# A change to a kernel

A Trainium2 kernel in Tile. Each change is traced through the code before it is run; then its result is given, and at the end why.

## The kernel

This version passes the check below.

~~~python
from contextlib import ExitStack
import concourse.bass as bass
import concourse.tile as tile
from concourse import mybir
from concourse._compat import with_exitstack
from concourse.bass import ts
from concourse.masks import make_identity
F32 = mybir.dt.float32
BF16 = mybir.dt.bfloat16
AF = mybir.ActivationFunctionType
ALU = mybir.AluOpType
AX = mybir.AxisListType
P = 128
GROUP = 512
BPG = GROUP // P
BAND = 8
QBLK = 16
AHEAD = 2
EPS = 1e-5
SIXTH = 1.0 / 6.0
@with_exitstack
def preln_xpos_retention_fp4_ffn_kernel(
    ctx: ExitStack,
    tc: tile.TileContext,
    x: bass.AP,
    w_q: bass.AP,
    w_k: bass.AP,
    w_v: bass.AP,
    w_gate: bass.AP,
    w_up: bass.AP,
    w_down: bass.AP,
    rope: bass.AP,
    decay: bass.AP,
    out: bass.AP,
):
    nc = tc.nc
    B, L, H = x.shape
    F = w_gate.shape[0]
    HC = H // P
    NB = L // P
    NG = L // GROUP
    FH = F // 2
    FC = -(-F // P)
    WR = 88
    WC = F // WR
    cpool = ctx.enter_context(tc.tile_pool(name="consts", bufs=1))
    act_p = ctx.enter_context(tc.tile_pool(name="acts", bufs=4))
    prob_p = ctx.enter_context(tc.tile_pool(name="probs", bufs=2))
    ffn_p = ctx.enter_context(tc.tile_pool(name="ffn", bufs=2))
    small = ctx.enter_context(tc.tile_pool(name="small", bufs=4))
    ps_s = ctx.enter_context(tc.tile_pool(name="ps_s", bufs=2, space=bass.MemoryType.PSUM))
    ps_t = ctx.enter_context(tc.tile_pool(name="ps_t", bufs=2, space=bass.MemoryType.PSUM))
    ps_m = ctx.enter_context(tc.tile_pool(name="ps_m", bufs=2, space=bass.MemoryType.PSUM))
    x_tiles = {}
    def load_x(b, g):
        if b >= B:
            return
        t = act_p.tile([P, BPG, H], F32, tag="x", bufs=5, name=f"x_{b}_{g}")
        nc.sync.dma_start(
            t, x[b, g * GROUP : (g + 1) * GROUP, :].rearrange("(c p) d -> p c d", p=P)
        )
        x_tiles[b, g] = t
    load_x(0, 0)
    ident = cpool.tile([P, P], F32, name="ident")
    make_identity(nc, ident)
    neg_half = cpool.tile([P, BPG], F32, name="neg_half")
    nc.gpsimd.memset(neg_half, -0.5)
    w_pair = {}
    for name, src in (("q", w_q), ("k", w_k)):
        raw = prob_p.tile([P, L], F32, tag="p", name=f"w{name}_raw")[:, : HC * H]
        raw = raw.rearrange("p (c d) -> p c d", c=HC)
        nc.sync.dma_start(raw, src.rearrange("(c p) d -> p c d", p=P))
        t = cpool.tile([P, HC, 2, H // 2], F32, name=f"w{name}_pair")
        for half in range(2):
            nc.vector.tensor_copy(t[:, :, half, :], raw[:, :, half::2])
        w_pair[name] = t
    wv_sb = cpool.tile([P, HC, H], F32, name="wv_sb")
    nc.sync.dma_start(wv_sb, w_v.rearrange("(c p) d -> p c d", p=P))
    rope_sb = cpool.tile([P, 4, L], F32, name="rope_sb")
    for g in range(NG):
        nc.sync.dma_start(
            rope_sb[:, :, ts(g, GROUP)],
            rope[:, :, g * GROUP : (g + 1) * GROUP].rearrange("t p l -> p t l"),
        )
        if g + 1 < NG:
            load_x(0, g + 1)
    decay_sb = cpool.tile([P, 2 * BAND + 1, P], F32, name="decay_sb")
    nc.sync.dma_start(decay_sb, decay)
    wg_t = cpool.tile([P, HC, F], F32, name="wg_t")
    wu_t = cpool.tile([P, HC, F], F32, name="wu_t")
    wd_t = cpool.tile([P, FC, H], F32, name="wd_t")
    def layernorm_scale(mv, n, name):
        r = small.tile([P, BPG], F32, tag="rstd", name=f"rstd_{name}")
        nc.vector.tensor_scalar(r[:, :n], mv[:, :n, 1], EPS, None, ALU.add)
        nc.gpsimd.tensor_tensor(r[:, :n], r[:, :n], neg_half[:, :n], ALU.pow)
        return r
    def fp4_normalize(t, rows, n, name):
        nb = n // QBLK
        v = t[:rows, :n]
        v3 = v.rearrange("p (k e) -> p k e", e=QBLK)
        amax = small.tile([P, F // QBLK], F32, tag="amax", bufs=2, name=f"amax_{name}")[:rows, :nb]
        y = small.tile([P, F // QBLK], F32, tag="sixth", bufs=2, name=f"sixth_{name}")[:rows, :nb]
        res = small.tile([P, F // QBLK], F32, tag="res", bufs=2, name=f"res_{name}")[:rows, :nb]
        scale = small.tile([P, F // QBLK], F32, tag="scale", name=f"scale_{name}")[:rows, :nb]
        inv = small.tile([P, F // QBLK], F32, tag="inv", bufs=2, name=f"inv_{name}")[:rows, :nb]
        nc.vector.tensor_reduce(amax, v3, AX.X, ALU.max, apply_absolute_value=True)
        nc.vector.tensor_scalar(y, amax, SIXTH, None, ALU.mult)
        nc.vector.scalar_tensor_tensor(res, y, -4.0, amax, ALU.mult, ALU.add)
        nc.vector.scalar_tensor_tensor(res, y, -2.0, res, ALU.mult, ALU.add)
        nc.vector.scalar_tensor_tensor(scale, res, SIXTH, y, ALU.mult, ALU.add)
        nc.vector.tensor_scalar(scale, scale, 1e-12, None, ALU.max)
        nc.vector.reciprocal(inv, scale)
        nc.gpsimd.tensor_tensor(
            v3, v3, inv.unsqueeze(2).broadcast_to([rows, nb, QBLK]), ALU.mult
        )
        mag = ffn_p.tile([P, F], F32, tag="mag", name=f"mag_{name}")[:rows, :n]
        sgn = ffn_p.tile([P, F], BF16, tag="sgn", name=f"sgn_{name}")[:rows, :n]
        nc.scalar.activation(mag, v, AF.Abs)
        nc.scalar.activation(sgn, v, AF.Sign)
        return v3, mag, sgn, scale, name
    def fp4_round(v3, mag, sgn, scale, name):
        rows, nb, _ = v3.shape
        n = nb * QBLK
        lo = ffn_p.tile([P, F], BF16, tag="lo", bufs=1, name=f"lo_{name}")[:rows, :n]
        hi = ffn_p.tile([P, F], BF16, tag="hi", name=f"hi_{name}")[:rows, :n]
        nc.vector.tensor_scalar(hi, mag, 5.0, 2.0, ALU.is_gt, ALU.mult)
        for mid in (3.5, 2.5):
            nc.vector.scalar_tensor_tensor(hi, mag, mid, hi, ALU.is_gt, ALU.add)
        nc.vector.tensor_scalar(lo, mag, 1.75, None, ALU.is_gt)
        for mid in (1.25, 0.75, 0.25):
            nc.vector.scalar_tensor_tensor(lo, mag, mid, lo, ALU.is_gt, ALU.add)
        nc.vector.scalar_tensor_tensor(hi, lo, 0.5, hi, ALU.mult, ALU.add)
        nc.gpsimd.tensor_tensor(hi, hi, sgn, ALU.mult)
        nc.gpsimd.tensor_tensor(
            v3,
            hi.rearrange("p (k e) -> p k e", e=QBLK),
            scale.unsqueeze(2).broadcast_to([rows, nb, QBLK]),
            ALU.mult,
        )
    def ffn_weights():
        for name, src, dst in (("g", w_gate, wg_t), ("u", w_up, wu_t)):
            raw = prob_p.tile([P, L], F32, tag="p", name=f"w{name}_rows")
            nc.sync.dma_start(
                raw[:WR, : WC * H].rearrange("p (c k) -> p c k", c=WC),
                src.rearrange("(c p) k -> p c k", p=WR),
            )
            for c2 in range(WC // 2):
                fp4_round(*fp4_normalize(raw[:, c2 * 2 * H : (c2 + 1) * 2 * H], WR, 2 * H, f"w{name}{c2}"))
                pt = ps_t.tile([P, 512], F32, tag="t", name=f"pt_w{name}{c2}")
                for kc in range(HC):
                    for j in range(2):
                        nc.tensor.transpose(
                            pt[:, (kc * 2 + j) * WR : (kc * 2 + j + 1) * WR],
                            raw[:WR, (c2 * 2 + j) * H + kc * P : (c2 * 2 + j) * H + (kc + 1) * P],
                            ident[:WR, :WR],
                        )
                nc.scalar.copy(
                    dst[:, :, c2 * 2 * WR : (c2 + 1) * 2 * WR],
                    pt[:, : HC * 2 * WR].rearrange("p (k r) -> p k r", k=HC),
                )
        raw = prob_p.tile([P, L], F32, tag="p", name="wd_rows")
        nc.sync.dma_start(
            raw[:, : HC * F].rearrange("p (c k) -> p c k", c=HC),
            w_down.rearrange("(c p) k -> p c k", p=P),
        )
        for c in range(HC):
            fp4_round(*fp4_normalize(raw[:, c * F : (c + 1) * F], P, F, f"wd{c}"))
        for fc in range(FC):
            w = min(P, F - fc * P)
            pt = ps_t.tile([P, 512], F32, tag="t", name=f"pt_wd{fc}")
            for c in range(HC):
                nc.tensor.transpose(
                    pt[:w, ts(c, P)], raw[:, c * F + fc * P : c * F + fc * P + w], ident
                )
            nc.scalar.copy(wd_t[:w, fc, :], pt[:w, :H])
    qt, kt, vt = {}, {}, {}
    def project(b, g):
        xt = x_tiles[b, g]
        mv = small.tile([P, BPG, 2], F32, tag="mv4", bufs=2, name=f"mv_{b}_{g}")
        for c in range(BPG):
            st = small.tile([P, 6], F32, tag="st", name=f"st_{b}_{g}_{c}")
            nc.vector.bn_stats(st, xt[:, c, :])
            nc.vector.bn_aggr(mv[:, c, :], st)
        rstd = layernorm_scale(mv, BPG, f"a{b}_{g}")
        xn_t = act_p.tile([P, HC, GROUP], F32, tag="xn_t", bufs=2, name=f"xnt_{b}_{g}")
        for c2 in range(BPG // 2):
            pt = ps_t.tile([P, HC, 2, P], F32, tag="t", name=f"pt_x_{b}_{g}_{c2}")
            for j in range(2):
                c = c2 * 2 + j
                xn = ffn_p.tile([P, H], F32, tag="xn", bufs=1, name=f"xn_{b}_{g}_{c}")
                nc.vector.tensor_scalar(
                    xn, xt[:, c, :], mv[:, c, 0:1], rstd[:, c : c + 1], ALU.subtract, ALU.mult
                )
                for hc in range(HC):
                    nc.tensor.transpose(pt[:, hc, j, :], xn[:, ts(hc, P)], ident)
            nc.scalar.copy(
                xn_t[:, :, c2 * 2 * P : (c2 + 1) * 2 * P], pt.rearrange("p h j t -> p h (j t)")
            )
        for name, dst, row in (("q", qt, 0), ("k", kt, 2)):
            cos = rope_sb[:, row, ts(g, GROUP)]
            sin = rope_sb[:, row + 1, ts(g, GROUP)]
            pp = ps_s.tile([P, 2, GROUP], F32, tag="s", name=f"pp_{name}_{b}_{g}")
            for half in range(2):
                for hc in range(HC):
                    nc.tensor.matmul(
                        pp[:, half, :],
                        w_pair[name][:, hc, half, :],
                        xn_t[:, hc, :],
                        start=(hc == 0),
                        stop=(hc == HC - 1),
                    )
            t = act_p.tile([P, 2, GROUP], F32, tag=f"{name}t", name=f"{name}t_{b}_{g}")
            for half, (op, other) in enumerate(((ALU.subtract, 1), (ALU.add, 0))):
                rot = act_p.tile([P, GROUP], F32, tag="rot", bufs=2, name=f"rot_{name}{half}_{b}_{g}")
                nc.vector.tensor_tensor(t[:, half, :], pp[:, half, :], cos, ALU.mult)
                nc.vector.tensor_tensor(rot, pp[:, other, :], sin, ALU.mult)
                nc.gpsimd.tensor_tensor(t[:, half, :], t[:, half, :], rot, op)
            dst[b, g] = t
        v = act_p.tile([P, BPG, H], F32, tag="vt", name=f"v_{b}_{g}")
        for c2 in range(BPG // 2):
            pv = ps_m.tile([P, 2, H], F32, tag="m", name=f"pv_{b}_{g}_{c2}")
            for j in range(2):
                for hc in range(HC):
                    nc.tensor.matmul(
                        pv[:, j, :],
                        xn_t[:, hc, ts(c2 * 2 + j, P)],
                        wv_sb[:, hc, :],
                        start=(hc == 0),
                        stop=(hc == HC - 1),
                    )
            nc.scalar.copy(v[:, c2 * 2 : (c2 + 1) * 2, :], pv)
        vt[b, g] = v
    raw_scores, prob = {}, {}
    def scores(n):
        b, i = divmod(n, NB)
        q = qt[b, i // BPG]
        pss = []
        m2 = small.tile([P, 2], F32, tag="m2", name=f"m2_{n}")
        for half in range(2):
            ps = ps_s.tile([P, 2, GROUP], F32, tag="s", name=f"s_{n}_{half}")
            for dc in range(2):
                for j in range(2):
                    nc.tensor.matmul(
                        ps[:, j, :],
                        q[:, dc, ts(i % BPG, P)],
                        kt[b, half * 2 + j][:, dc, :],
                        start=(dc == 0),
                        stop=(dc == 1),
                    )
            nc.vector.tensor_reduce(m2[:, half : half + 1], ps, AX.XY, ALU.max)
            pss.append(ps)
        nmax = small.tile([P, 1], F32, tag="nmax", name=f"nmax_{n}")
        nc.vector.tensor_reduce(nmax, m2, AX.X, ALU.max, negate=True)
        raw_scores[n] = (pss, nmax)
    def exponentials(n):
        pss, nmax = raw_scores.pop(n)
        pr = prob_p.tile([P, L], F32, tag="p", name=f"p_{n}")
        sums = small.tile([P, 2], F32, tag="sums", name=f"sums_{n}")
        for half in range(2):
            nc.scalar.activation(
                pr[:, half * 2 * GROUP : (half + 1) * 2 * GROUP],
                pss[half].rearrange("p j k -> p (j k)"),
                AF.Exp,
                bias=nmax,
                accum_out=sums[:, half : half + 1],
            )
        prob[n] = (pr, sums)
    mid = {}
    turned = {}
    def chunks_of(n):
        i = n % NB
        lo, hi = max(0, i - BAND), min(NB - 1, i + BAND)
        return [range(j, min(j + BPG, hi + 1)) for j in range(lo, hi + 1, BPG)]
    def turn_p(n, c):
        chunks, pr = chunks_of(n), prob[n][0]
        if c >= len(chunks):
            return
        pt = ps_t.tile([P, BPG, P], F32, tag="t", name=f"pt_p_{n}_{c}")
        for j, k in enumerate(chunks[c]):
            nc.tensor.transpose(pt[:, j, :], pr[:, ts(k, P)], ident)
        p_t = prob_p.tile([P, BPG, P], F32, tag="p_t", bufs=4, name=f"p_t_{n}_{c}")
        d0, w = chunks[c][0] - n % NB + BAND, len(chunks[c])
        nc.vector.tensor_tensor(
            p_t[:, :w, :], pt[:, :w, :], decay_sb[:, d0 : d0 + w, :], ALU.mult
        )
        turned[n, c] = p_t
    def attend(n):
        b, i = divmod(n, NB)
        chunks = chunks_of(n)
        po = ps_m.tile([P, H], F32, tag="m", name=f"o_{n}")
        for c, keys in enumerate(chunks):
            turn_p(n, c + AHEAD)
            p_t = turned.pop((n, c))
            for j, k in enumerate(keys):
                nc.tensor.matmul(
                    po,
                    p_t[:, j, :],
                    vt[b, k // BPG][:, k % BPG, :],
                    start=(k == chunks[0][0]),
                    stop=(k == chunks[-1][-1]),
                )
        _, sums = prob.pop(n)
        rs = small.tile([P, 1], F32, tag="rs", name=f"rs_{n}")
        nc.vector.tensor_tensor(rs, sums[:, 0:1], sums[:, 1:2], ALU.add)
        nc.vector.reciprocal(rs, rs)
        x1 = ffn_p.tile([P, H], F32, tag="x1", bufs=4, name=f"x1_{n}")
        nc.vector.scalar_tensor_tensor(
            x1, po, rs, x_tiles[b, i // BPG][:, i % BPG, :], ALU.mult, ALU.add
        )
        st = small.tile([P, 6], F32, tag="st", name=f"st2_{n}")
        mv = small.tile([P, 1, 2], F32, tag="mv1", bufs=2, name=f"mv2_{n}")
        nc.vector.bn_stats(st, x1)
        nc.vector.bn_aggr(mv[:, 0, :], st)
        rstd = layernorm_scale(mv, 1, f"f{n}")
        xq = ffn_p.tile([P, H], F32, tag="xq", name=f"xq_{n}")
        nc.vector.tensor_scalar(xq, x1, mv[:, 0, 0:1], rstd[:, 0:1], ALU.subtract, ALU.mult)
        mid[n] = (x1, xq)
        return fp4_normalize(xq, P, H, f"x{n}")
    hid = {}
    def turn_xq(n):
        x1, xq = mid.pop(n)
        pt = ps_t.tile([P, HC, P], F32, tag="t", name=f"pt_xq_{n}")
        for hc in range(HC):
            nc.tensor.transpose(pt[:, hc, :], xq[:, ts(hc, P)], ident)
        xq_t = ffn_p.tile([P, HC, P], F32, tag="xq_t", bufs=1, name=f"xq_t_{n}")
        nc.scalar.copy(xq_t, pt)
        mid[n] = (x1, xq_t)
    def gate_up(n):
        x1, xq_t = mid.pop(n)
        pss = []
        for what, w in (("gate", wg_t), ("up", wu_t)):
            ps = ps_s.tile([P, 2, GROUP], F32, tag="s", name=f"{what}_{n}")
            for hc in range(HC):
                for half in range(2):
                    nc.tensor.matmul(
                        ps[:, half, :FH],
                        xq_t[:, hc, :],
                        w[:, hc, ts(half, FH)],
                        start=(hc == 0),
                        stop=(hc == HC - 1),
                    )
            pss.append(ps[:, :, :FH])
        sl = ffn_p.tile([P, 2, FH], F32, tag="silu", bufs=1, name=f"silu_{n}")
        nc.scalar.activation(sl, pss[0], AF.Silu)
        h = ffn_p.tile([P, F], F32, tag="h", name=f"h_{n}")
        nc.vector.tensor_tensor(h.rearrange("p (j f) -> p j f", j=2), pss[1], sl, ALU.mult)
        hid[n] = (x1, h)
        return fp4_normalize(h, P, F, f"h{n}")
    def turn_h(n):
        x1, h = hid.pop(n)
        h_t = ffn_p.tile([P, FC, P], F32, tag="h_t", bufs=1, name=f"h_t_{n}")
        for f0 in range(0, FC, 4):
            nf = min(4, FC - f0)
            pt = ps_t.tile([P, 4, P], F32, tag="t", name=f"pt_h_{n}_{f0}")
            full = 0
            for j in range(nf):
                w = min(P, F - (f0 + j) * P)
                full += w == P
                nc.tensor.transpose(
                    pt[:w, j, :], h[:, (f0 + j) * P : (f0 + j) * P + w], ident
                )
            nc.scalar.copy(h_t[:, f0 : f0 + full, :], pt[:, :full, :])
            if full < nf:
                w = F - (FC - 1) * P
                nc.scalar.copy(h_t[:w, FC - 1, :], pt[:w, nf - 1, :])
        hid[n] = (x1, h_t)
    def down(n):
        b, i = divmod(n, NB)
        x1, h_t = hid.pop(n)
        pd = ps_m.tile([P, H], F32, tag="m", name=f"d_{n}")
        for fc in range(FC):
            w = min(P, F - fc * P)
            nc.tensor.matmul(
                pd, h_t[:w, fc, :], wd_t[:w, fc, :], start=(fc == 0), stop=(fc == FC - 1)
            )
        o = ffn_p.tile([P, H], F32, tag="o", name=f"out_{n}")
        nc.vector.tensor_tensor(o, pd, x1, ALU.add)
        nc.sync.dma_start(out[b, ts(i, P), :], o)
    total = B * NB
    def feed_forward(n, more, halves):
        if 0 <= n - 3 < total:
            turn_h(n - 3)
        if 0 <= n - 2 < total:
            halves.append(gate_up(n - 2))
        more(1)
        for half in halves:
            fp4_round(*half)
        more(2)
        if 0 <= n - 3 < total:
            down(n - 3)
        more(3)
    for n in range(total + 3):
        b, i = divmod(n, NB)
        if n < total and i == 0:
            if n:
                for c in range(AHEAD):
                    turn_p(n - 1, c)
                turn_xq(n - 2)
            halves = [attend(n - 1)] if n else []
            project(b, 0)
            feed_forward(n, lambda g: project(b, g), halves)
            load_x(b + 1, 0)
            scores(n)
            exponentials(n)
            if n == 0:
                ffn_weights()
            continue
        if n - 1 < total:
            for c in range(AHEAD):
                turn_p(n - 1, c)
        if n < total:
            scores(n)
        if 0 <= n - 2 < total:
            turn_xq(n - 2)
        if n < total:
            exponentials(n)
        halves = []
        if n - 1 < total:
            halves.append(attend(n - 1))
            bp, ip = divmod(n - 1, NB)
            if ip % BPG == BPG - 1 and ip // BPG + 1 < NG:
                load_x(bp + 1, ip // BPG + 1)
        feed_forward(n, lambda g: None, halves)
def _rope_tables(np, L, D):
    f4 = np.float32
    half = D // 2
    at = np.arange(L, dtype=f4)
    base = ((np.arange(0, D, 2, dtype=f4) + f4(0.4 * D)) / f4(1.4 * D)).astype(np.float64)
    power = (at / f4(512.0)).astype(np.float64)
    scale = (base[:, None] ** power[None, :]).astype(f4)
    expo = (np.arange(half, dtype=f4) / f4(half)).astype(np.float64)
    inv_freq = f4(1.0) / (10000.0**expo).astype(f4)
    angle = (inv_freq[:, None] * at[None, :]).astype(np.float64)
    cos, sin = np.cos(angle).astype(f4), np.sin(angle).astype(f4)
    inverse = f4(1.0) / scale
    return np.ascontiguousarray(np.stack([cos * scale, sin * scale, cos * inverse, sin * inverse]))
def _decay_blocks(np):
    at = np.arange(P)
    away = np.arange(-BAND, BAND + 1) * P
    d = np.abs(away[None, :, None] + at[:, None, None] - at[None, None, :])
    return (np.float64(np.float32(0.9)) ** d).astype(np.float32)
_INS = [
    "L0_attn_X", "L0_attn_W_Q", "L0_attn_W_K", "L0_attn_W_V",
    "L0_ffn_w_gate", "L0_ffn_w_up", "L0_ffn_w_down",
]
def kernel(**inputs):
    import numpy as _np
    import concourse.bacc as _bacc
    from concourse.bass_utils import run_bass_kernel_spmd as _run
    nc = _bacc.Bacc("TRN2", target_bir_lowering=False, num_devices=1)
    given = {name: _np.ascontiguousarray(inputs[name]) for name in _INS}
    shape = given["L0_attn_X"].shape
    given["rope"] = _rope_tables(_np, shape[1], shape[2])
    given["decay"] = _decay_blocks(_np)
    arrays, args = {}, []
    for name, a in given.items():
        arrays[f"in_{name}_dram"] = a
        args.append(
            nc.dram_tensor(f"in_{name}_dram", a.shape, mybir.dt.from_np(a.dtype), kind="ExternalInput").ap()
        )
    args.append(nc.dram_tensor("out_0_dram", shape, F32, kind="ExternalOutput").ap())
    with tile.TileContext(nc) as tc:
        preln_xpos_retention_fp4_ffn_kernel(tc, *args)
    r = _run(nc, [arrays], core_ids=[0])
    return r.results[0]["out_0_dram"]
~~~

## The check

Each version is built for the chip and then run in the instruction-level simulator with its race detector on. The run must end, and the outputs must be finite and agree with the reference within bounds. A version can fail by a data race, a semaphore race, a deadlock, NaN or inf, wrong values, a read of memory that it has not written, or a refusal by the build. The simulator fills memory that was never written with NaN and refuses most reads of bytes that still belong to an earlier tile. Tile gives a tile its slot at its first write; tiles of one tag take their slots in the order in which the code first writes them, while other ready work may be reordered; a deadlock over slots is found when the kernel is built.

## Change 1, to the kernel above

~~~diff
--- before.py
+++ after.py
@@ -13,7 +13,7 @@
 P = 128
 GROUP = 512
 BPG = GROUP // P
-BAND = 8
+BAND = 7
 QBLK = 16
 AHEAD = 2
 EPS = 1e-5
@@ -51,16 +51,23 @@
     ps_s = ctx.enter_context(tc.tile_pool(name="ps_s", bufs=2, space=bass.MemoryType.PSUM))
     ps_t = ctx.enter_context(tc.tile_pool(name="ps_t", bufs=2, space=bass.MemoryType.PSUM))
     ps_m = ctx.enter_context(tc.tile_pool(name="ps_m", bufs=2, space=bass.MemoryType.PSUM))
-    x_tiles = {}
-    def load_x(b, g):
-        if b >= B:
+    groups, residual = {}, {}
+    def load_group(k):
+        if k >= B * NG:
             return
-        t = act_p.tile([P, BPG, H], F32, tag="x", bufs=5, name=f"x_{b}_{g}")
-        nc.sync.dma_start(
-            t, x[b, g * GROUP : (g + 1) * GROUP, :].rearrange("(c p) d -> p c d", p=P)
-        )
-        x_tiles[b, g] = t
-    load_x(0, 0)
+        b, g = divmod(k, NG)
+        at = slice(g * GROUP, (g + 1) * GROUP)
+        xt = act_p.tile([P, BPG, H], F32, tag="x", bufs=2, name=f"x_{k}")
+        nc.sync.dma_start(xt, x[b, at, :].rearrange("(c p) d -> p c d", p=P))
+        tables = act_p.tile([P, 4, GROUP], F32, tag="rope", bufs=2, name=f"rope_{k}")
+        nc.sync.dma_start(tables, rope[:, :, at].rearrange("t p l -> p t l"))
+        groups[k] = (xt, tables)
+    def load_residual(n):
+        b, i = divmod(n, NB)
+        t = act_p.tile([P, H], F32, tag="xr", bufs=3, name=f"xr_{n}")
+        nc.sync.dma_start(t, x[b, ts(i, P), :])
+        residual[n] = t
+    load_group(0)
     ident = cpool.tile([P, P], F32, name="ident")
     make_identity(nc, ident)
     neg_half = cpool.tile([P, BPG], F32, name="neg_half")
@@ -76,14 +83,7 @@
         w_pair[name] = t
     wv_sb = cpool.tile([P, HC, H], F32, name="wv_sb")
     nc.sync.dma_start(wv_sb, w_v.rearrange("(c p) d -> p c d", p=P))
-    rope_sb = cpool.tile([P, 4, L], F32, name="rope_sb")
-    for g in range(NG):
-        nc.sync.dma_start(
-            rope_sb[:, :, ts(g, GROUP)],
-            rope[:, :, g * GROUP : (g + 1) * GROUP].rearrange("t p l -> p t l"),
-        )
-        if g + 1 < NG:
-            load_x(0, g + 1)
+    load_group(1)
     decay_sb = cpool.tile([P, 2 * BAND + 1, P], F32, name="decay_sb")
     nc.sync.dma_start(decay_sb, decay)
     wg_t = cpool.tile([P, HC, F], F32, name="wg_t")
@@ -174,20 +174,21 @@
                 )
             nc.scalar.copy(wd_t[:w, fc, :], pt[:w, :H])
     qt, kt, vt = {}, {}, {}
-    def project(b, g):
-        xt = x_tiles[b, g]
-        mv = small.tile([P, BPG, 2], F32, tag="mv4", bufs=2, name=f"mv_{b}_{g}")
+    normed = {}
+    def normalize(k):
+        xt = groups[k][0]
+        mv = small.tile([P, BPG, 2], F32, tag="mv4", bufs=2, name=f"mv_{k}")
         for c in range(BPG):
-            st = small.tile([P, 6], F32, tag="st", name=f"st_{b}_{g}_{c}")
+            st = small.tile([P, 6], F32, tag="st", name=f"st_{k}_{c}")
             nc.vector.bn_stats(st, xt[:, c, :])
             nc.vector.bn_aggr(mv[:, c, :], st)
-        rstd = layernorm_scale(mv, BPG, f"a{b}_{g}")
-        xn_t = act_p.tile([P, HC, GROUP], F32, tag="xn_t", bufs=2, name=f"xnt_{b}_{g}")
+        rstd = layernorm_scale(mv, BPG, f"a{k}")
+        xn_t = act_p.tile([P, HC, GROUP], F32, tag="xn_t", bufs=1, name=f"xnt_{k}")
         for c2 in range(BPG // 2):
-            pt = ps_t.tile([P, HC, 2, P], F32, tag="t", name=f"pt_x_{b}_{g}_{c2}")
+            pt = ps_t.tile([P, HC, 2, P], F32, tag="t", name=f"pt_x_{k}_{c2}")
             for j in range(2):
                 c = c2 * 2 + j
-                xn = ffn_p.tile([P, H], F32, tag="xn", bufs=1, name=f"xn_{b}_{g}_{c}")
+                xn = ffn_p.tile([P, H], F32, tag="xn", bufs=2, name=f"xn_{k}_{c}")
                 nc.vector.tensor_scalar(
                     xn, xt[:, c, :], mv[:, c, 0:1], rstd[:, c : c + 1], ALU.subtract, ALU.mult
                 )
@@ -196,29 +197,32 @@
             nc.scalar.copy(
                 xn_t[:, :, c2 * 2 * P : (c2 + 1) * 2 * P], pt.rearrange("p h j t -> p h (j t)")
             )
-        for name, dst, row in (("q", qt, 0), ("k", kt, 2)):
-            cos = rope_sb[:, row, ts(g, GROUP)]
-            sin = rope_sb[:, row + 1, ts(g, GROUP)]
-            pp = ps_s.tile([P, 2, GROUP], F32, tag="s", name=f"pp_{name}_{b}_{g}")
-            for half in range(2):
-                for hc in range(HC):
-                    nc.tensor.matmul(
-                        pp[:, half, :],
-                        w_pair[name][:, hc, half, :],
-                        xn_t[:, hc, :],
-                        start=(hc == 0),
-                        stop=(hc == HC - 1),
-                    )
-            t = act_p.tile([P, 2, GROUP], F32, tag=f"{name}t", name=f"{name}t_{b}_{g}")
-            for half, (op, other) in enumerate(((ALU.subtract, 1), (ALU.add, 0))):
-                rot = act_p.tile([P, GROUP], F32, tag="rot", bufs=2, name=f"rot_{name}{half}_{b}_{g}")
-                nc.vector.tensor_tensor(t[:, half, :], pp[:, half, :], cos, ALU.mult)
-                nc.vector.tensor_tensor(rot, pp[:, other, :], sin, ALU.mult)
-                nc.gpsimd.tensor_tensor(t[:, half, :], t[:, half, :], rot, op)
-            dst[b, g] = t
-        v = act_p.tile([P, BPG, H], F32, tag="vt", name=f"v_{b}_{g}")
+        normed[k] = xn_t
+    def project_rotated(k, name, dst, row, bufs):
+        tables, xn_t = groups[k][1], normed[k]
+        cos, sin = tables[:, row, :], tables[:, row + 1, :]
+        pp = ps_s.tile([P, 2, GROUP], F32, tag="s", name=f"pp_{name}_{k}")
+        for half in range(2):
+            for hc in range(HC):
+                nc.tensor.matmul(
+                    pp[:, half, :],
+                    w_pair[name][:, hc, half, :],
+                    xn_t[:, hc, :],
+                    start=(hc == 0),
+                    stop=(hc == HC - 1),
+                )
+        t = act_p.tile([P, 2, GROUP], F32, tag=f"{name}t", bufs=bufs, name=f"{name}t_{k}")
+        for half, (op, other) in enumerate(((ALU.subtract, 1), (ALU.add, 0))):
+            rot = act_p.tile([P, GROUP], F32, tag="rot", bufs=2, name=f"rot_{name}{half}_{k}")
+            nc.vector.tensor_tensor(t[:, half, :], pp[:, half, :], cos, ALU.mult)
+            nc.vector.tensor_tensor(rot, pp[:, other, :], sin, ALU.mult)
+            nc.gpsimd.tensor_tensor(t[:, half, :], t[:, half, :], rot, op)
+        dst[divmod(k, NG)] = t
+    def project_v(k):
+        xn_t = normed[k]
+        v = act_p.tile([P, BPG, H], F32, tag="vt", bufs=6, name=f"v_{k}")
         for c2 in range(BPG // 2):
-            pv = ps_m.tile([P, 2, H], F32, tag="m", name=f"pv_{b}_{g}_{c2}")
+            pv = ps_m.tile([P, 2, H], F32, tag="m", name=f"pv_{k}_{c2}")
             for j in range(2):
                 for hc in range(HC):
                     nc.tensor.matmul(
@@ -229,7 +233,13 @@
                         stop=(hc == HC - 1),
                     )
             nc.scalar.copy(v[:, c2 * 2 : (c2 + 1) * 2, :], pv)
-        vt[b, g] = v
+        vt[divmod(k, NG)] = v
+    PARTS = (
+        normalize,
+        lambda k: project_rotated(k, "k", kt, 2, 2 * NG),
+        lambda k: project_rotated(k, "q", qt, 0, NG + 1),
+        project_v,
+    )
     raw_scores, prob = {}, {}
     def scores(n):
         b, i = divmod(n, NB)
@@ -305,7 +315,7 @@
         nc.vector.reciprocal(rs, rs)
         x1 = ffn_p.tile([P, H], F32, tag="x1", bufs=4, name=f"x1_{n}")
         nc.vector.scalar_tensor_tensor(
-            x1, po, rs, x_tiles[b, i // BPG][:, i % BPG, :], ALU.mult, ALU.add
+            x1, po, rs, residual.pop(n), ALU.mult, ALU.add
         )
         st = small.tile([P, 6], F32, tag="st", name=f"st2_{n}")
         mv = small.tile([P, 1, 2], F32, tag="mv1", bufs=2, name=f"mv2_{n}")
@@ -377,50 +387,40 @@
         nc.vector.tensor_tensor(o, pd, x1, ALU.add)
         nc.sync.dma_start(out[b, ts(i, P), :], o)
     total = B * NB
-    def feed_forward(n, more, halves):
-        if 0 <= n - 3 < total:
-            turn_h(n - 3)
-        if 0 <= n - 2 < total:
-            halves.append(gate_up(n - 2))
-        more(1)
-        for half in halves:
-            fp4_round(*half)
-        more(2)
-        if 0 <= n - 3 < total:
-            down(n - 3)
-        more(3)
+    for g in range(NG):
+        for part in PARTS:
+            part(g)
+        load_group(g + 2)
     for n in range(total + 3):
         b, i = divmod(n, NB)
-        if n < total and i == 0:
-            if n:
-                for c in range(AHEAD):
-                    turn_p(n - 1, c)
-                turn_xq(n - 2)
-            halves = [attend(n - 1)] if n else []
-            project(b, 0)
-            feed_forward(n, lambda g: project(b, g), halves)
-            load_x(b + 1, 0)
-            scores(n)
-            exponentials(n)
-            if n == 0:
-                ffn_weights()
-            continue
-        if n - 1 < total:
+        if n - 1 < total and n:
             for c in range(AHEAD):
                 turn_p(n - 1, c)
         if n < total:
+            load_residual(n)
             scores(n)
         if 0 <= n - 2 < total:
             turn_xq(n - 2)
         if n < total:
             exponentials(n)
+        if n == 0:
+            ffn_weights()
         halves = []
-        if n - 1 < total:
+        if 0 <= n - 1 < total:
             halves.append(attend(n - 1))
-            bp, ip = divmod(n - 1, NB)
-            if ip % BPG == BPG - 1 and ip // BPG + 1 < NG:
-                load_x(bp + 1, ip // BPG + 1)
-        feed_forward(n, lambda g: None, halves)
+        k = NG + n // BPG
+        if k < B * NG:
+            PARTS[n % BPG](k)
+            if n % BPG == BPG - 1:
+                load_group(k + 2)
+        if 0 <= n - 3 < total:
+            turn_h(n - 3)
+        if 0 <= n - 2 < total:
+            halves.append(gate_up(n - 2))
+        for half in halves:
+            fp4_round(*half)
+        if 0 <= n - 3 < total:
+            down(n - 3)
 def _rope_tables(np, L, D):
     f4 = np.float32
     half = D // 2
~~~

### Trace

1. Hunks in order.
- `BAND` goes from 8 to 7: `decay_sb`, `_decay_blocks`, `chunks_of` and `d0` follow it.
- `load_x` is replaced by `load_group(k)` (tags `x` bufs 2, `rope` bufs 2) and `load_residual(n)` (tag `xr` bufs 3).
- `rope_sb` is removed and `load_group(1)` added.
- `project` is split into `normalize`, `project_rotated`, `project_v`. `xn_t` goes to bufs 1, `xn` to 2, `kt` to 2*NG, `qt` to NG+1, `vt` to 6.
- `attend` reads `residual.pop(n)`.
- `feed_forward` and the special case for `i == 0` go. One loop now carries one of `PARTS` per block.

2. Shapes. `pt` as `[P, HC, 2, P]` must fit one 2 KiB bank, and `half * 2 + j` covers four groups, so HC=2, H=256, NG=4, L=2048, NB=16. `WC * H` fits L with WR=88, which is consistent with F=704, FC=6. B is not printed, so each count below is made for a general B.

3. Does BAND=7 drop terms that matter? The first dropped block offset is 8, whose nearest pair is 7*128+1 = 897 apart. 0.9^897 is about 9e-42, multiplied by a probability of at most 1. That is far below fp32 resolution of the result. `_decay_blocks` yields 15 blocks and `decay_sb` is `[P, 15, P]`. At i=0 the keys are 0..7, two chunks, and d0=7, then 11, ending at 15. At i=8 the keys are 1..15, chunks 4,4,4,3, with d0=0,4,8,12 and 12+3=15. At i=15 the keys are 8..15, d0=0 and 4. All are in bounds, and `AHEAD`=2 chunks always exist.

4. Who writes x and the rope tables before the reads? `load_group(0)` and `(1)` precede the projection loop. After g=0 comes `load_group(2)`, and after g=3 comes `load_group(5)`. At n=0, `normalize(4)` reads group 4, loaded after g=2. At n=3, `load_group(6)` follows k=4's last part. With two slots, x_6 reuses x_4's slot after `normalize(4)`, and its table reuses the one read at n=1 (k) and n=2 (q). The `rope` slice uses g from `divmod(k, NG)`, so batch 1 restarts at position 0. Rows are 2,3 for k and 0,1 for q, as before. Past B*NG the load returns, and `if k < B * NG` skips the part.

5. `xn_t` has one buffer. Is it rewritten while still needed? Group k writes it at n%4==0 and `project_v(k)` reads it last at n%4==3; the next write is one iteration later. In the first loop all four parts of g run before `normalize(g + 1)`. The slot's release depends on those matmuls, so the copy waits for reads already earlier in the code.

6. `kt` with 8 slots: kt_0..3 serve batch 0 and kt_4..7 are written at n=1,5,9,13. kt_8 comes at n=17 and takes kt_0's slot, last read by `scores(15)`. No wait points forward.

7. `qt` with 5 slots: q_4 at n=2 takes the fifth. q_5 at n=6 needs q_0 free, last read by `scores(3)`. q_6 at n=10 needs q_1, last `scores(7)`. q_8 at n=18 needs q_3, last `scores(15)`. Each reader precedes the writer.

8. `vt` with 6 slots is the tight one. v_4 at n=3 and v_5 at n=7 fill it. v_6 at n=11 needs v_0, holding keys 0..3. The last reader has i-7 ≤ 3, so i=10, which is `attend(10)`, in iteration n=11. Does it stand before `project_v(6)`? The body runs `halves.append(attend(n - 1))` and only then `PARTS[n % BPG](k)`. It does. v_7 at n=15 needs v_1 (keys 4..7), last read by `attend(14)`, again in n=15 and earlier. v_8 at n=19 needs v_2, last `attend(15)` at n=16. v_10 at n=27 needs v_4, last `attend(26)` in n=27. With the old BAND a later attend would have been needed, so the two changes fit together.

9. Could slots cycle in PSUM? Tag `s`: two slots of two banks. `scores(n)` takes both and `exponentials(n)` frees both, with only `turn_xq` (tag `t`) between; `pp` and the gate/up tiles come later. Tag `m`: `po`, then two `pv`, then `pd`, each read before the next third tile. Tag `t`: `turn_p` takes two, each freed by the multiply into `p_t`, which has four slots and at most three live. The total is 4+2+2 = 8 banks, unchanged.

10. Tag `p` with two slots at n=0: p_0 is live while the three weight tiles pass one at a time through the other. p_1 follows `wd_rows`, and p_2 follows `attend(0)`. There is no forward wait.

11. Residuals: `load_residual(n)` at n is popped by `attend(n)` at n+1, so two are live in three slots. Rows `ts(i, P)` of batch b equal the former chunk i%BPG of group i//BPG. The operand is fp32 `[P, H]` in SBUF for a Vector instruction whose only PSUM tensor is `po`; the Trainium skill's PSUM page allows one tensor input from PSUM.

12. Loop order of the FFN: `attend(n-1)`, part, `turn_h(n-3)`, `gate_up(n-2)`, rounds, `down(n-3)`. Both halves hold `mag`/`sgn` (2 slots) until rounded. `turn_xq(n-2)` at n reads an xq rounded at n-1, and `turn_h(n-3)` reads an h rounded at n-1. `x1` is live over three iterations in four slots. Weights come at n=0, and their first use is at n=2.

13. Ends: n=0 skips `turn_p` and attend. n=total runs `attend(total-1)`; n=total+1 runs `turn_xq` and gate_up of total-1, and n=total+2 its `turn_h` and `down`. Batch crossing at n=16 uses kt_4..7, complete by n=13, and v_7 by n=15.

14. Space per partition. Removed or old: x 20480, q/k/v 49152, xn_t 8192, rope 32768, decay 8704, xn 1024, together 120320. New: x 8192, rope 16384, xr 3072, q/k/v 77824, xn_t 4096, decay 7680, xn 2048, together 119296. Usage falls by 1024 bytes.

15. Weighing: no fault was found. The riskiest new access is `project_v(6)` overwriting v_0 at n=11; it is closed by `attend(n - 1)` standing before `PARTS[n % BPG](k)` together with `BAND = 7`. The forecast is a pass.

Verdict before the run: it passes the check (chance of passing: 94 in 100).

### Result

The version passed the check. It also gave the right result on a Trainium2 chip.

## Why change 1 passed

A near version deadlocked:

~~~text
DeadlockException: Deadlock detected!
Tile x_9_3549 (needed by I-3550, InstDMACopy from kernel.py::61) is waiting for a slot of tag 'x' of pool 'acts' (bufs=2); all of that tag's slots are held by x_7_2004, x_8_2796.
Tile rope_9_3551 (needed by I-3552, InstDMACopy from kernel.py::63) is waiting for a slot of tag 'rope' of pool 'acts' (bufs=2); all of that tag's slots are held by rope_7_2006, rope_8_2798.
Tile xr_14_3283 (needed by I-3284, InstDMACopy from kernel.py::68) is waiting for a slot of tag 'xr' of pool 'acts' (bufs=3); all of that tag's slots are held by xr_11_2699, xr_12_2891, xr_13_3101.
[cut]
~~~

From that version to this one:

~~~diff
--- before.py
+++ after.py
@@ -14,5 +14,5 @@
 GROUP = 512
 BPG = GROUP // P
-BAND = 8
+BAND = 7
 QBLK = 16
 AHEAD = 2
~~~

The tightest place is tag `vt` with `bufs=6`. `v_4` (n=3) and `v_5` (n=7) fill the slots, so `v_6` at n=11 needs the slot of `v_0`, keys 0..3. With `BAND = 7`, `lo = max(0, i - BAND)` makes i=10 the last reader, and `attend(10)` runs at n=11, ahead of `PARTS[n % BPG](k)`. The slot is therefore freed by readers that stand earlier.

With `BAND = 8`, i=11 still reads key 3. `attend(11)` runs at n=12, after `project_v(6)`. Likely the cycle closes through tag `m`: `pv_6_0` and `pv_6_1` hold both slots until their copies into `v_6` run, while `d_8` and then `o_11` queue behind them.

The printed message is cut and names no `vt` tile, but its lines fit. `xr_14` waits on `xr_11`, `xr_12`, `xr_13`, so `attend(11)` never released its residual. `x_9` and `rope_9` wait behind groups 7 and 8; group 7 is first read at n=12. The deciding rule, slots at first write and in code order within a tag, comes from the stated check, and the window arithmetic comes from the code.

The dropped blocks begin 8*128-127 = 897 positions away, where the decay is about 9e-42.

The trace in hindsight. Step 8 decided it: it names `v_6` against `v_0` at n=11, places `attend(10)` ahead of it, and notes that the old band needed a later attend. The near version's deadlock agrees. Recounts hold: five `qt` slots with `q_5` at n=6 after `scores(3)`, `v_10` at n=27 after `attend(26)`, eight PSUM banks, and 120320 against 119296 bytes. Step 2 infers H, NG and F from shapes, since the input sizes are not printed. The pass settles the slot order in steps 5 to 10 for the build, and the chip result supports the truncated band of step 3.

To carry over. When a change gives a sliding-window buffer fewer slots than the data it walks over, find the last window that reads the oldest tile and check that it stands in the code before the write that reuses the slot; here one block of band width moves that reader past the write.
